# A change to a kernel

A Trainium2 kernel in raw Bass. Each change is traced through the code before it is run; then its result is given, and at the end why.

## The inputs

From the reference program:

~~~python
kernel_name = 'mk_xattn_ffn_d2_seqx_r8_9ba844'
~~~

The reference program's inputs, by name, type and shape:

~~~text
x: float32 [16, 128, 128]
ctx_768: float32 [16, 128, 96]
L0_xattn_Wq: float32 [128, 128]
L0_xattn_bq: float32 [128]
L0_xattn_Wk: float32 [96, 128]
L0_xattn_bk: float32 [128]
L0_xattn_Wv: float32 [96, 128]
L0_xattn_bv: float32 [128]
L0_ffn_Wg: float32 [128, 8]
L0_ffn_W1: float32 [8, 128, 256]
L0_ffn_W2: float32 [8, 256, 128]
L1_xattn_Wq: float32 [128, 1024]
L1_xattn_Wk: float32 [96, 1024]
L1_xattn_Wv: float32 [96, 1024]
L1_xattn_Wo: float32 [1024, 128]
L1_xattn_bo: float32 [128]
L1_ffn_gate_wi: float32 [128, 512]
L1_ffn_gate_bi: float32 [512]
L1_ffn_gate_wo: float32 [512, 128]
L1_ffn_gate_bo: float32 [128]
L1_ffn_exp_wi: float32 [8, 128, 512]
L1_ffn_exp_bi: float32 [8, 512]
L1_ffn_exp_wo: float32 [8, 512, 128]
L1_ffn_exp_bo: float32 [8, 128]
~~~

## The kernel

This version passes the check below. Parts that the changes do not touch are left out, as marked.

~~~python
from contextlib import ExitStack
import concourse.bass as bass
from concourse import mybir
F32 = mybir.dt.float32
BF16 = mybir.dt.bfloat16
I32 = mybir.dt.int32
U32 = mybir.dt.uint32
ALU = mybir.AluOpType
ACT = mybir.ActivationFunctionType
AX = mybir.AxisListType
P = 128
B = 16
TD = 96
GT = 4
G = B // GT
N = GT * P
HEADS, DH = 16, 64
PAIRS = HEADS // 2
E8 = 8
F0 = 256 // P
F1 = 512 // P
EPS = 1e-5
SLOTS = 2 * P
SELU_SCALE = 1.0507009873554805
SELU_ALPHA = 1.6732632423543772
LN_ALPHA = 0.5147757231540873
def stretch(ap, axis, n):
    return ap.broadcast_to([n if k == axis else m for k, m in enumerate(ap.shape)])
def build(nc, x, ctxT, Wq0, bq0, Wk0, bk0, Wv0, bv0, Wg, W1, W2, Wq1, Wk1, Wv1, Wo1, bo1,
          gwi, gbi, gwo, gbo, ewi, ebi, ewo, ebo, out):
    with ExitStack() as stack:
        def sb(name, shape, dt=F32):
            return stack.enter_context(nc.sbuf_tensor(name, shape, dt))
        sems = {}
        def sem(name):
            if name not in sems:
                sems[name] = stack.enter_context(nc.semaphore(name))
            return sems[name]
        def wait(eng, name, n):
            if not isinstance(n, int) or n > 0:
                eng.wait_ge(sem(name), n)
# ... lines 42 to 51 left out
        wk1, wv1 = sb("wk1", [TD, PAIRS, P]), sb("wv1", [TD, PAIRS, P])
        bo1r = sb("bo1r", [P, P])
        gwis, gwos = sb("gwis", [P, F1, P]), sb("gwos", [P, F1, P])
        gbic, gbor = sb("gbic", [P, F1]), sb("gbor", [P, P])
# ... lines 56 to 59 left out
        before = sb("before", [P, P])
# ... lines 61 to 72 left out
        ctxb = [sb(f"ctxb{i}", [TD, P]) for i in range(2)]
# ... lines 74 to 92 left out
        hidD = [[h[:, F0 * i:F0 * (i + 1), :].rearrange("p a n -> p (a n)") for h in hid for i in range(2)],
                [pb[:, i, :, :].rearrange("p a n -> p (a n)") for i in range(F1)]]
        top = sb("top", [P, GT, 8])
        topi = sb("topi", [P, GT, 8], U32)
# ... lines 97 to 100 left out
        glog = [sb(f"glog{i}", [P, GT, P]) for i in range(2)]
        w0 = sb("w0", [P, B, E8])
        w_e = sb("w_e", [P, B, E8])
        topD, topiD = sb("topD", [P, B, 8]), sb("topiD", [P, B, 8], U32)
        topfD = sb("topfD", [P, B, 2])
        needed = sb("needed", [P, B])
# ... lines 107 to 116 left out
        xc = sb("xc", [P, SLOTS])
        wc3 = sb("wc3", [P, 2, 3, E8])
        wc, wcs, wcT = sb("wc", [P, 2, E8]), sb("wcs", [P, 2, E8]), sb("wcT", [E8, 2, P])
        yacc = sb("yacc", [P, 2, P])
        rest, rest_p = sb("rest", [P, 2 * P]), sb("rest_p", [P, P])
        ps = [stack.enter_context(nc.psum_tensor(f"ps{i}", [P, GT, P], F32)) for i in range(8)]
        block = stack.enter_context(nc.Block())
        def tile(t, buffer, n=1):
            return buffer[:, t:t + n, :] if isinstance(t, int) else buffer[:, bass.ds(t, n), :]
        def gate_chunk(n):
            g, f = n // F1, (0, 2, 3, 1)[n % F1]
            return g, f, ps[F1 * (g % 2) + f]
        def chunk_buffer(buffers, n):
            return buffers[n % 2][:, F0 * (n // 2 % 2):F0 * (n // 2 % 2 + 1), :]
        class Chain:
            def __init__(self, eng, name):
                self.eng, self.sem = eng, sem(name)
                self.base, self.n = 0, 0
            def link(self, instruction, carried=False):
                self.n += 1
                instruction.then_inc(self.sem, 1)
                self.eng.wait_ge(self.sem, self.base + self.n)
                if carried and not isinstance(self.base, int):
                    carry_wait(self.eng)
            def loop(self, i, step):
                self.before, self.start = (self.base, self.n), self.n
                self.base = self.base + i * step
                self.step = step
            def end(self, turns):
                assert self.n - self.start == self.step, self.n - self.start
                self.base, self.n = self.before[0] + turns * self.step, self.before[1]
        def carry_wait(eng):
            if eng is nc.vector:
                eng.tensor_copy(carrier[:], neghalf[:, 0:1])
            else:
                eng.tensor_tensor(carrier_p[:], neghalf[:, 0:1], neghalf[:, 0:1], ALU.add)
        @block.sync
        def _(sp):
            def load(dst, src, name):
                sp.dma_start(dst, src).then_inc(sem(name), 16)
            xv = x.rearrange("b p d -> p b d")
            cv = ctxT.rearrange("d (b p) -> d b p", b=B)
            for g in range(G):
                load(xs[:, GT * g:GT * (g + 1), :], xv[:, GT * g:GT * (g + 1), :], f"x_in{g}")
                if g == 0:
# ... lines 162 to 166 left out
                    load(bk0c[:], bk0.rearrange("(p a) -> p a", a=1), "a_in")
                    load(bv0r[:], stretch(bv0.rearrange("(a n) -> a n", a=1), 0, P), "a_in")
            load(wg[:], Wg, "b_in")
            load(w1, W1.rearrange("p (e f n) -> p e f n", e=E8, f=F0), "b_in")
            load(w2, W2.rearrange("p (e f n) -> p e f n", e=E8, f=F0), "b_in")
            load(wq1[:], Wq1.rearrange("p (c n) -> p c n", c=PAIRS), "c_in")
            load(wk1[:], Wk1.rearrange("p (c n) -> p c n", c=PAIRS), "c_in")
            load(wv1[:], Wv1.rearrange("p (c n) -> p c n", c=PAIRS), "c_in")
            load(wo1[:], Wo1.rearrange("p (c n) -> p c n", c=PAIRS), "c_in")
            for b in range(2):
                load(ctxb[b][:], cv[:, b, :], f"ctx_in{b}")
            load(bo1r[:], stretch(bo1.rearrange("(a n) -> a n", a=1), 0, P), "c_in")
            load(gwis[:], gwi.rearrange("p (c n) -> p c n", c=F1), "d_in")
            load(gwos[:], gwo.rearrange("p (c n) -> p c n", c=F1), "d_in")
            load(gbic[:], gbi, "d_in")
            load(gbor[:], stretch(gbo.rearrange("(a n) -> a n", a=1), 0, P), "d_in")
            load(ewis[:], ewi.rearrange("p (e f n) -> p e f n", e=E8, f=F1), "e_in")
            load(ewos[:], ewo.rearrange("p (e f n) -> p e f n", e=E8, f=F1), "e_in")
            load(ebic[:], ebi.rearrange("p (e f) -> p e f", e=E8), "e_in")
            load(ebos[:], ebo, "e_in")
            with sp.Fori(0, G - 1) as g:
                sp.wait_ge(sem("A_v"), g + 1)
                load(ctxg[:], cv[:, bass.ds(GT * g + GT, GT), :], "ctxg_in")
            with sp.Fori(0, B // 2 - 1) as i:
                for par in range(2):
                    sp.wait_ge(sem("C_v1"), 2 * i + par + 1)
                    load(ctxb[par][:], cv[:, bass.ds(2 * i + 2 + par, 1), :], f"ctx_in{par}")
            sp.wait_ge(sem("E_count"), 1)
            n_chunks = sp.value_load(nchi[0:1, 0:1], min_val=1, max_val=B // 2)
            ov = out.rearrange("b p d -> p b d")
            for q in range(G):
                sp.wait_ge(sem("E_x"), G * n_chunks + q + 1)
                sp.dma_start(ov[:, GT * q:GT * (q + 1), :], xs[:, GT * q:GT * (q + 1), :]).then_inc(sem("stored"), 16)
            sp.wait_ge(sem("stored"), 16 * G)
        @block.gpsimd
        def _(pool):
            pool.memset(neghalf[:], -0.5).then_inc(sem("filled"), 1)
            pool.memset(var[:], 1.0).then_inc(sem("filled"), 1)
# ... lines 205 to 218 left out
            def power(index):
                pool.wait_ge(sem("ln_var"), index + 1)
                pool.tensor_tensor(rstd[:], var[:], neghalf[:], ALU.pow).then_inc(sem("ln_rstd"), 1)
# ... lines 222 to 224 left out
            def bias(b):
                pool.wait_ge(sem("C_ln"), b + 1)
                pool.tensor_tensor(tile(b, xs), tile(b, xs), bo1r[:].unsqueeze(1), ALU.add)\
                    .then_inc(sem("C_biased"), 1)
            chain = Chain(pool, "pool")
            def keep(d, par, source=xnD):
                pool.wait_ge(sem("C_ln"), d + 5)
                hi, mid, lo = (tile(d, xn3[:, k, :, :]) for k in range(3))
                xd, rp = source[par][:].unsqueeze(1), rest_p[:].unsqueeze(1)
                chain.link(pool.tensor_copy(hi, xd), carried=True)
                chain.link(pool.tensor_tensor(rp, xd, hi, ALU.subtract))
                chain.link(pool.tensor_copy(mid, rp), carried=True)
                chain.link(pool.tensor_tensor(rp, rp, mid, ALU.subtract))
                pool.tensor_copy(lo, rp).then_inc(sem("D_kept"), 1)
                pool.wait_ge(sem("D_kept"), d + 1)
# ... lines 240 to 266 left out
        CONST = 8
        @block.tensor
        def _(pe):
            def mm(dst, lhsT, rhs, start=True, stop=True):
                return pe.matmul(dst, lhsT, rhs, start=start, stop=stop)
            pe.sem_inc(sem("B_y"), 2)
            pe.wait_ge(sem("const"), CONST)
            def a_project_k(n):
                pe.wait_ge(sem("A_ln"), n + 1)
                wait(pe, "B_lshift", n)
                for t in range(GT):
                    last = pe.transpose(ps[6][:, t, :], xng[:, t, :], ident[:])
                last.then_inc(sem("A_tr"), 1)
                pe.wait_ge(sem("ctxg_in"), 16 * n + 16)
                wait(pe, "B_xT", n)
                mm(ps[7][:], wk0[:], ctxg[:]).then_inc(sem("A_k"), 1)
            def a_project_qv(n):
                pe.wait_ge(sem("A_xT"), n + 1)
                mm(ps[6][:], wq0[:], xTg[:]).then_inc(sem("A_q"), 1)
                pe.wait_ge(sem("A_k_out"), n + 1)
                for t in range(GT):
                    last = mm(ps[7][:, t, :], ctxg[:, t, :], wv0[:])
                last.then_inc(sem("A_v"), 1)
            def a_scores(n):
                pe.wait_ge(sem("A_q_out"), n + 1)
                for t in range(GT):
                    last = mm(ps[6][:, t, :], qT[1][:, t, :], kT[1][:, t, :])
                last.then_inc(sem("A_s"), 1)
            def a_transpose(n):
                pe.wait_ge(sem("A_exp"), n + 1)
                pe.wait_ge(sem("A_v_out"), n + 1)
                for t in range(GT):
                    last = pe.transpose(ps[7][:, t, :], prob[0][:, t, :], ident[:])
                last.then_inc(sem("A_ptr"), 1)
            def a_attend(n):
                pe.wait_ge(sem("A_pT"), n + 1)
                for t in range(GT):
                    last = mm(ps[6][:, t, :], probT[0][:, t, :], vA[:, t, :])
                last.then_inc(sem("A_o"), 1)
            def b_transpose(n):
                pe.wait_ge(sem("B_ln"), n + 1)
                for t in range(GT):
                    last = pe.transpose(ps[7][:, t, :], xng[:, t, :], ident[:])
                last.then_inc(sem("B_tr"), 1)
            def b_logits(n):
                pe.wait_ge(sem("B_xT"), n + 1)
                for t in range(GT):
                    last = mm(ps[6][:, t, 0:E8], xTg[:, t, :], wg[:])
                last.then_inc(sem("B_l"), 1)
            def hidden(g, e):
                if e == 0:
                    pe.wait_ge(sem("B_xT_all"), g + 1)
                pe.wait_ge(sem("B_relu"), E8 * g + e + 1)
                for f in range(F0):
                    last = mm(ps[F0 * (e % 2) + f][:], w1[:, e, f, :], tile(GT * g, xT_all, GT))
                    last.then_inc(sem("B_h"), 1)
            def output(g, e):
                pe.wait_ge(sem("B_relu"), 2 + E8 * g + e + 1)
                pe.wait_ge(sem("B_y_out"), E8 * g + e + 1)
                for t in range(GT):
                    for f in range(F0):
                        last = mm(ps[4 + e % 2][:, t, :], hidB[e % 2][f][:, P * t:P * t + P], w2[:, e, f, :],
                                  start=f == 0, stop=f == F0 - 1)
                last.then_inc(sem("B_y"), 1)
            def experts(g, n=None):
                steps = {0: a_project_k, 1: a_project_qv, 2: a_scores, 3: a_transpose, 4: a_attend, 6: b_transpose}
                hidden(g, 0)
                b_logits(g)
                for e in range(E8):
                    if n is None and e == E8 - 2:
                        pe.wait_ge(sem("B_relu"), 2 + E8 * g + e + 1)
                        transpose_x(0, 0, d=False)
                    if e + 1 < E8:
                        hidden(g, e + 1)
                    if n is None and e == E8 - 1:
                        project_q(0, 0)
                    output(g, e)
                    if n is not None and e in steps:
                        steps[e](n)
# ... lines 346 to 350 left out
            for c in range(2):
                for i in range(GT):
                    last = mm(ps[c][:, i, :], wk1[:, GT * c + i, :], ctxb[0][:])
                last.then_inc(sem(f"C_k{c}"), 1)
            for c in range(2):
                mm(ps[2 + c][:], ctxb[0][:], wv1[:, GT * c:GT * (c + 1), :]).then_inc(sem(f"C_v{c}"), 1)
            b_transpose(0)
            pe.wait_ge(sem("b_in"), 16 * 3)
# ... lines 359 to 362 left out
            def gate_hidden(n):
                g, f, bank = gate_chunk(n)
                if n == 0:
                    pe.wait_ge(sem("d_in"), 16 * 4)
                wait(pe, "D_u", n - 2 * F1 + 1)
                if f == 1:
                    wait(pe, "D_glog", g - 1)
                mm(bank[:], gwis[:, f, :], xT_all[:, GT * g:GT * (g + 1), :]).then_inc(sem("D_h"), 1)
            def transposes_p(b, u):
                for a in range(2):
                    pe.wait_ge(sem(f"C_prob{u}{a}"), b + 1)
                    wait(pe, f"C_pT{1 - u}{a}", b if u == 0 else b + 1)
                    for h in range(GT):
                        last = pe.transpose(ps[4 + a][:, h, :], prob[2 * u + a][:, h, :], ident[:])
                    last.then_inc(sem(f"C_ptr{u}{a}"), 1)
            def attend(b, s, u):
                if u == 0:
                    pe.wait_ge(sem("C_v0_out"), b + 1)
                    pe.wait_ge(sem("C_v1_out"), b + 1)
                wait(pe, f"C_hT{u}", b)
                for a in range(2):
                    pe.wait_ge(sem(f"C_pT{u}{a}"), b + 1)
                    for h in range(GT):
                        last = mm(ps[6 + u][DH * a:DH * (a + 1), h, :], v[s][:, 2 * GT * u + 2 * h + a, :],
                                  probT[2 * u + a][:, h, :])
                last.then_inc(sem(f"C_o{u}"), 1)
            def scores(b, s, u):
                if u == 0:
                    for name in ("C_q0_out", "C_q1_out", "C_k0_out", "C_k1_out"):
                        pe.wait_ge(sem(name), b + 1)
                for a in range(2):
                    wait(pe, f"C_exp{1 - u}{a}", b if u == 0 else b + 1)
                for h in range(GT):
                    for a in range(2):
                        last = mm(ps[2 + a][:, h, :], qT[s][DH * a:DH * (a + 1), GT * u + h, :],
                                  kT[s][DH * a:DH * (a + 1), GT * u + h, :])
                last.then_inc(sem(f"C_s{u}"), 1)
            def transpose_x(b, s, d=True, x=True):
                pe.wait_ge(sem("C_ln"), b + 1)
                wait(pe, "C_v0_out", b if x else B)
                if isinstance(b, int) and b == 1:
                    pe.wait_ge(sem("C_q1_out"), 1)
                if not x:
                    wait(pe, "C_xT", b)
                if d:
                    last = pe.transpose(ps[0][:, 1, :], xnD[s][:], ident[:])
                if x:
                    last = pe.transpose(ps[0][:, 0, :], xn[s][:], ident[:])
                last.then_inc(sem("C_xtr"), 1)
            def project_q(b, s):
                pe.wait_ge(sem("C_xT"), b + 1)
                wait(pe, "C_v1_out", b)
                for c, bank in ((0, 1), (1, 0)):
                    for i in range(GT):
                        last = mm(ps[bank][:, i, :], wq1[:, GT * c + i, :], xT[s][:])
                    last.then_inc(sem(f"C_q{c}"), 1)
            def project_k(b, s, n_ctx, after_out):
                pe.wait_ge(sem(f"ctx_in{s}"), n_ctx)
                for c in range(2):
                    bank = c
                    pe.wait_ge(sem(f"C_q{1 - c}_out"), b + 1)
                    if c == 1:
                        wait(pe, "C_x", after_out)
                    for i in range(GT):
                        last = mm(ps[bank][:, i, :], wk1[:, GT * c + i, :], ctxb[s][:])
                    last.then_inc(sem(f"C_k{c}"), 1)
            def project_v(b, s):
                for c in range(2):
                    pe.wait_ge(sem(f"C_k{c}_out"), b + 1)
                    mm(ps[c][:], ctxb[s][:], wv1[:, GT * c:GT * (c + 1), :]).then_inc(sem(f"C_v{c}"), 1)
            def project_out(b, has_next):
                pe.wait_ge(sem("C_hT0"), b + 1)
                pe.wait_ge(sem("C_hT1"), b + 1)
                if has_next:
                    pe.wait_ge(sem("C_q0_out"), b + 3)
                else:
                    pe.wait_ge(sem("C_v1_out"), B)
                    wait(pe, "C_x", b)
                for c in range(PAIRS):
                    last = mm(ps[1][:, 0, :], headsT[:, c, :], wo1[:, c, :], start=c == 0, stop=c == PAIRS - 1)
                last.then_inc(sem("C_out"), 1)
            def body(b, s, n_ctx, first=False, last=False):
                transpose_x(b + 1, 1 - s, d=not isinstance(b, int) or b >= 3, x=not last)
                scores(b, s, 0)
                if not first:
                    transposes_p(b - 1, 1)
                if not last:
                    project_q(b + 1, 1 - s)
                else:
                    pe.wait_ge(sem("C_xT"), B + 1)
                    gate_hidden(0)
                if not first:
                    attend(b - 1, 1 - s, 1)
                transposes_p(b, 0)
                scores(b, s, 1)
                attend(b, s, 0)
                if not first:
                    project_out(b - 1, not last)
                if not last:
                    project_k(b + 1, 1 - s, n_ctx, b)
                    project_v(b + 1, 1 - s)
            experts(G - 1)
            pe.wait_ge(sem("B_y_out"), 2 + E8 * G)
            for b in range(4):
                body(b, b % 2, 16 * (1 + (b + 1) // 2) , first=b == 0)
            with pe.Fori(0, B // 2 - 3) as i:
                body(2 * i + 4, 0, 16 * i + 48)
                body(2 * i + 5, 1, 16 * i + 64)
            body(B - 2, 0, 16 * (B // 2))
            body(B - 1, 1, None, last=True)
            pe.wait_ge(sem("C_exp10"), B)
            gate_hidden(1)
            transposes_p(B - 1, 1)
            pe.wait_ge(sem("C_exp11"), B)
            gate_hidden(2)
# ... lines 478 to 483 left out
            for g in range(G):
                if g + 1 == G - 1:
                    pe.wait_ge(sem("C_ln"), B + 4)
                    pe.wait_ge(sem("D_u"), F1 + 1)
                    for i, source in enumerate((xnD[1], xnD[0], xn[1])):
                        last = pe.transpose(ps[F1][:, i, :], source[:], ident[:])
                    last.then_inc(sem("C_xtr"), 1)
                    pe.wait_ge(sem("C_xT"), B + 2)
                if g + 1 < G:
                    for n in range(F1 * (g + 1), F1 * (g + 2)):
                        gate_hidden(n)
                pe.wait_ge(sem("D_selu"), F1 * (g + 1))
                bank = gate_chunk(F1 * g + F1 - 1)[2]
                for t in range(GT):
                    for f in range(F1):
                        last = mm(bank[:, t, :], hidD[g % 2][f][:, P * t:P * t + P],
                                  gwos[:, f, :], start=f == 0, stop=f == F1 - 1)
                last.then_inc(sem("D_l"), 1)
            pe.wait_ge(sem("E_rowsum"), 1)
            mm(ps[5][:, 0, 0:1], before[:], rowsum[:])
            mm(ps[5][:, 1, 0:1], ones[:], rowsum[:]).then_inc(sem("E_ranked"), 1)
            pe.wait_ge(sem("e_in"), 16 * 4)
            pe.wait_ge(sem("D_kept"), B)
            pe.wait_ge(sem("E_count"), 1)
            n_chunks = pe.value_load(nchi[0:1, 0:1], min_val=1, max_val=B // 2)
            xcb, wcb = ps[6][:, 0:2, :], ps[7][:, 0, 0:2 * 3 * E8].rearrange("p (h k) -> p h k", h=2)
            def transpose_pick(c, q):
                pe.wait_ge(sem("E_xc"), c + 1)
                if q > 0:
                    pe.wait_ge(sem("E_pickT"), G * c + q)
                bank = ps[6][:].rearrange("p t n -> p (t n)").bitcast(BF16).rearrange("p (t h n) -> p t h n", t=GT, h=2)
                for t in range(GT):
                    for h in range(2):
                        last = pe.transpose(bank[:, t, h, :], pick[:, GT * q + t, P * h:P * h + P], identb[:])
                last.then_inc(sem("E_ptr"), 1)
            with pe.Fori(0, n_chunks) as c:
                pe.wait_ge(sem("E_x"), G * (c + 1))
                for t in range(B):
                    if t % GT == 0:
                        pe.wait_ge(sem("E_pick"), G * c + t // GT + 1)
                    for k in range(3):
                        last = mm(xcb, xn3[:, k, t, :], pick[:, t, :], start=t == 0 and k == 0, stop=t == B - 1 and k == 2)
                last.then_inc(sem("E_gx"), 1)
                def hidden(e):
                    for i in range(2):
                        pe.wait_ge(sem("E_u"), 2 * (E8 * c + e) + i + 1)
                        for f in range(2):
                            last = mm(ps[2 * (e % 2) + i][:, 2 * f:2 * f + 2, :], ewis[:, e, 2 * i + f, :], xc[:])
                        last.then_inc(sem("E_h"), 1)
                def output(e):
                    pe.wait_ge(sem("E_hid"), 4 + 2 * (E8 * c + e + 1))
                    pe.wait_ge(sem("E_y_out"), E8 * c + e + 1)
                    for h in range(2):
                        for f in range(F1):
                            last = mm(ps[4 + e % 2][:, h, :], hid[e % 2][:, f, P * h:P * h + P], ewos[:, e, f, :],
                                      start=f == 0, stop=f == F1 - 1)
                    last.then_inc(sem("E_y"), 1)
# ... lines 541 to 575 left out
        def _(act):
            for name, n in (("B_relu", 2), ("E_u", 4)):
                act.sem_inc(sem(name), n)
            def a_project_k(n):
                act.wait_ge(sem("A_tr"), n + 1)
                act.copy(xTg[:], ps[6][:]).then_inc(sem("A_xT"), 1)
                act.wait_ge(sem("A_k"), n + 1)
                act.activation(kT[1][:, 0:GT, :], ps[7][:], ACT.Identity, bias=bk0c[:]).then_inc(sem("A_k_out"), 1)
            def a_project_q(n):
                act.wait_ge(sem("A_q"), n + 1)
                act.activation(qT[1][:, 0:GT, :], ps[6][:], ACT.Identity, bias=bq0c[:]).then_inc(sem("A_q_out"), 1)
            def a_exp(n):
                act.wait_ge(sem("A_shift"), n + 1)
                act.activation(prob[0][:], shifted[0][:], ACT.Exp, scale=P ** -0.5).then_inc(sem("A_exp"), 1)
            def a_copy_pT(n):
                act.wait_ge(sem("A_ptr"), n + 1)
                act.copy(probT[0][:], ps[7][:]).then_inc(sem("A_pT"), 1)
            def b_copy_xT(n):
                act.wait_ge(sem("B_tr"), n + 1)
                act.copy(tile(GT * n, xT_all, GT), ps[7][:]).then_inc(sem("B_xT_all"), 1)
                act.copy(xTg[:], ps[7][:]).then_inc(sem("B_xT"), 1)
            def b_exp(n):
                act.wait_ge(sem("B_lshift"), n + 1)
                act.activation(lg[:], rt1[:], ACT.Exp).then_inc(sem("B_lexp"), 1)
            def relu(g, e):
                act.wait_ge(sem("B_y"), E8 * g + e + 1)
                for f in range(F0):
                    act.wait_ge(sem("B_h"), F0 * (E8 * g + e) + f + 1)
                    last = act.activation(hidB[e % 2][f], ps[F0 * (e % 2) + f][:].rearrange("p t n -> p (t n)"), ACT.Relu)
                last.then_inc(sem("B_relu"), 1)
            def experts(g, n=None):
                steps = {1: a_project_k, 2: a_project_q, 3: a_exp, 4: a_copy_pT, 7: b_copy_xT}
                for e in range(E8):
                    relu(g, e)
                    if n is None and e == E8 - 2:
                        copy_x(0, 0, d=False)
                    if e == 1:
                        b_exp(g)
                    if n is not None and e in steps:
                        steps[e](n)
# ... lines 616 to 618 left out
            for c in range(2):
                act.wait_ge(sem(f"C_k{c}"), 1)
                act.copy(kT[0][:, GT * c:GT * (c + 1), :], ps[c][:]).then_inc(sem(f"C_k{c}_out"), 1)
            for c in range(2):
                act.wait_ge(sem(f"C_v{c}"), 1)
                act.copy(v[0][:, 8 * c:8 * (c + 1), :], ps[2 + c][:].rearrange("p t (h d) -> p (t h) d", d=DH))\
                    .then_inc(sem(f"C_v{c}_out"), 1)
            b_copy_xT(0)
            with act.Fori(0, G - 1) as g:
                experts(g, g + 1)
            def copy_pT(b, u):
                for a in range(2 - u):
                    act.wait_ge(sem(f"C_ptr{u}{a}"), b + 1)
                    wait(act, f"C_o{u}", b)
                    act.copy(probT[2 * u + a][:], ps[4 + a][:]).then_inc(sem(f"C_pT{u}{a}"), 1)
            def exp(b, u):
                for a in range(2):
                    act.wait_ge(sem(f"C_max{u}{a}"), b + 1)
                    wait(act, f"C_ptr{u}{a}", b)
                    for h in range(GT):
                        last = act.activation(prob[2 * u + a][:, h, :], ps[2 + a][:, h, :], ACT.Exp,
                                              bias=nmax[2 * u + a][:, h:h + 1],
                                              accum_out=psum[2 * u + a][:, h:h + 1] if a == 1 else None)
                    last.then_inc(sem(f"C_exp{u}{a}"), 1)
            def copy_x(b, s, d=True, x=True):
                act.wait_ge(sem("C_xtr"), b + 1)
                if d:
                    last = act.copy(tile(b - 4, xT_all), ps[0][:, 1:2, :])
                if x:
                    wait(act, "C_q1", b - 1)
                    last = act.copy(xT[s][:], ps[0][:, 0, :])
                last.then_inc(sem("C_xT"), 1)
            def copy_q(b, s):
                for c, bank in ((0, 1), (1, 0)):
                    act.wait_ge(sem(f"C_q{c}"), b + 1)
                    wait(act, "C_s1", b - 1)
                    act.activation(qT[s][:, GT * c:GT * (c + 1), :], ps[bank][:], ACT.Identity, scale=DH ** -0.5).then_inc(sem(f"C_q{c}_out"), 1)
            def copy_k(b, s):
                act.wait_ge(sem("C_k0"), b + 1)
                wait(act, "C_s1", b - 1)
                act.copy(kT[s][:, 0:GT, :], ps[0][:]).then_inc(sem("C_k0_out"), 1)
            def copy_v(b, s):
                act.wait_ge(sem("C_v0"), b + 1)
                wait(act, "C_o1", b - 1)
                act.copy(v[s][:, 0:8, 0:DH], ps[0][:].rearrange("p t (h d) -> p (t h) d", d=DH)).then_inc(sem("C_v0_out"), 1)
            def copy_heads(b, u):
                act.wait_ge(sem(f"C_o{u}"), b + 1)
                wait(act, "C_out", b)
                act.copy(headsT[:, GT * u:GT * (u + 1), :], ps[6 + u][:]).then_inc(sem(f"C_hT{u}"), 1)
            def body(b, s, first=False, last=False):
                copy_x(b + 1, 1 - s, d=not isinstance(b, int) or b >= 3, x=not last)
                if not first:
                    copy_pT(b - 1, 1)
                exp(b, 0)
                if not first:
                    copy_heads(b - 1, 1)
                if not last:
                    copy_q(b + 1, 1 - s)
                copy_pT(b, 0)
                exp(b, 1)
                if not last:
                    copy_k(b + 1, 1 - s)
                copy_heads(b, 0)
                if not last:
                    copy_v(b + 1, 1 - s)
            experts(G - 1)
            copy_q(0, 0)
            for b in range(4):
                body(b, b % 2, first=b == 0)
            with act.Fori(0, B // 2 - 3) as i:
                body(2 * i + 4, 0)
                body(2 * i + 5, 1)
            body(B - 2, 0)
            body(B - 1, 1, last=True)
            def gate_hidden(n):
                g, f, bank = gate_chunk(n)
                act.wait_ge(sem("D_h"), n + 1)
                wait(act, "D_selu", n - 3)
                bank = bank[:].rearrange("p (a t) n -> p a (t n)", a=2)
                act.activation(chunk_buffer(act_e, n), bank, ACT.Exp, bias=gbica[:, f:f + 1]).then_inc(sem("D_exp"), 1)
                act.activation(chunk_buffer(act_u, n), bank, ACT.Identity, bias=gbic[:, f:f + 1]).then_inc(sem("D_u"), 1)
            act.wait_ge(sem("D_bias"), 1)
            gate_hidden(0)
# ... lines 702 to 704 left out
            for n in range(2, F1 * G):
                if n == F1 * (G - 1):
                    act.wait_ge(sem("C_xtr"), B + 2)
                    act.copy(xT_all[:, B - 3:B, :], ps[F1][:, 0:3, :]).then_inc(sem("C_xT"), 1)
                gate_hidden(n)
            act.wait_ge(sem("E_count"), 1)
            n_chunks = act.value_load(nchi[0:1, 0:1], min_val=1, max_val=B // 2)
            with act.Fori(0, n_chunks) as c:
# ... lines 713 to 724 left out
                def copy_pick(q):
                    act.wait_ge(sem("E_ptr"), G * c + q + 1)
                    bank = ps[6][:].rearrange("p t n -> p (t n)").bitcast(BF16).rearrange("p (t h n) -> p t h n", t=GT, h=2)
                    act.copy(pickT[:, GT * q:GT * (q + 1), :, :], bank).then_inc(sem("E_pickT"), 1)
                for e in range(E8):
                    hidden(e)
# ... lines 731 to 733 left out
        def _(dve):
            chain = Chain(dve, "dve")
            link = chain.link
            def layer_norm(tiles, done, index):
                if not isinstance(index, int):
                    carry_wait(dve)
                for t, (src, _) in enumerate(tiles):
                    last = dve.bn_stats(stats[:, t, :], src)
                link(last, carried=True)
                for t in range(len(tiles)):
                    last = dve.bn_aggr(mv[:, t, :], stats[:, t, :])
                link(last)
                dve.tensor_scalar(var[:, 0:len(tiles)], mv[:, 0:len(tiles), 1], EPS, None, ALU.add).then_inc(sem("ln_var"), 1)
                dve.wait_ge(sem("ln_rstd"), index + 1)
                for t, (src, dst) in enumerate(tiles):
                    last = dve.tensor_scalar(dst, src, mv[:, t, 0:1], rstd[:, t:t + 1], ALU.subtract, ALU.mult)
                last.then_inc(sem(done), 1)
            def shift(bank, k, wait_free, done):
                link(dve.tensor_reduce(smax[k][:], ps[bank][:], AX.X, ALU.max))
                wait_free()
                dve.tensor_tensor(shifted[k][:], ps[bank][:], stretch(smax[k][:].unsqueeze(2), 2, P), ALU.subtract)\
                    .then_inc(sem(done), 1)
            def find_top(values, v=top, i=topi):
                for t in range(GT):
                    last = dve.max(v[:, t, :], values(t))
                link(last, carried=True)
                for t in range(GT):
                    last = dve.max_index(i[:, t, :], v[:, t, :], values(t))
                link(last)
            def place(value, index, r1, r2, r3, n, dst):
                link(dve.tensor_tensor(r3.unsqueeze(2), value[:, :, 0:1], value[:, :, 1:2], ALU.add))
                link(dve.reciprocal(r3, r3))
                link(dve.tensor_tensor(value[:, :, 0:2], value[:, :, 0:2], stretch(r3.unsqueeze(2), 2, 2), ALU.mult))
                eight = stretch(iota[:, 0:E8].unsqueeze(1), 1, n)
                for k, r in ((0, r1), (1, r2)):
                    last = dve.tensor_tensor(r, eight, stretch(index[:, :, k:k + 1], 2, E8), ALU.is_equal)
                link(last)
                for k, r in ((0, r1), (1, r2)):
                    last = dve.tensor_tensor(r, r, stretch(value[:, :, k:k + 1], 2, E8), ALU.mult)
                link(last)
                return dve.tensor_tensor(dst, r1, r2, ALU.add)
            for name, n in (("B_y_out", 2), ("E_hid", 4), ("E_y_out", 2), ("E_x", G)):
                dve.sem_inc(sem(name), n)
            dve.wait_ge(sem("filled"), 2)
            def group(n):
                return [(tile(GT * n + t, xs), xng[:, t:t + 1, :]) for t in range(GT)]
            def a_norm(n):
                wait(dve, "B_tr", n)
                layer_norm(group(n), "A_ln", 2 * n)
            def a_copy_v(n):
                dve.wait_ge(sem("A_v"), n + 1)
                dve.tensor_tensor(vA[:], ps[7][:], stretch(bv0r[:].unsqueeze(1), 1, GT), ALU.add)\
                    .then_inc(sem("A_v_out"), 1)
            def a_shift(n):
                dve.wait_ge(sem("A_s"), n + 1)
                shift(6, 0, lambda: None, "A_shift")
            def a_sum(n):
                dve.wait_ge(sem("A_exp"), n + 1)
                link(dve.tensor_reduce(ssum[0][:], prob[0][:], AX.X, ALU.add))
                link(dve.reciprocal(ssum[0][:], ssum[0][:]))
            def a_add(n):
                dve.wait_ge(sem("A_o"), n + 1)
                for t in range(GT):
                    xt = tile(GT * n + t, xs)
                    last = dve.scalar_tensor_tensor(xt, ps[6][:, t:t + 1, :], ssum[0][:, t:t + 1], xt, ALU.mult, ALU.add)
                last.then_inc(sem("A_x"), 1)
                dve.wait_ge(sem("A_x"), n + 1)
                layer_norm(group(n), "B_ln", 2 * n + 1)
# ... lines 802 to 814 left out
            def experts(g, n=None):
                steps = {1: a_copy_v, 2: a_shift, 3: a_sum, 4: a_add}
                if n is not None:
                    a_norm(n)
                b_route(g)
                for e in range(E8):
                    dve.wait_ge(sem("B_y"), 2 + E8 * g + e + 1)
                    for t in range(GT):
                        xt = tile(GT * g + t, xs)
                        last = dve.scalar_tensor_tensor(xt, ps[4 + e % 2][:, t:t + 1, :], tile(GT * g + t, w0)[:, 0, e:e + 1],
                                                        xt, ALU.mult, ALU.add)
                    last.then_inc(sem("B_y_out"), 1)
                    dve.wait_ge(sem("B_y_out"), 2 + E8 * g + e + 1)
                    if n is not None and e in steps:
                        steps[e](n)
# ... lines 830 to 843 left out
            def norm(b, s, c=True, d=True):
                tiles = []
                if d:
                    wait(dve, "D_kept", b - 3)
                    tiles.append((tile(b - 2, xs), xnD[s][:].unsqueeze(1)))
                if c:
                    tiles.append((tile(b + 2, xs), xn[s][:].unsqueeze(1)))
                wait(dve, "C_xtr", b + 1)
                layer_norm(tiles, "C_ln", 2 * G + b + 2)
            def peak(b, u):
                dve.wait_ge(sem(f"C_s{u}"), b + 1)
                for a in range(2):
                    dve.tensor_reduce(nmax[2 * u + a][:], ps[2 + a][:], AX.X, ALU.max, negate=True)\
                        .then_inc(sem(f"C_max{u}{a}"), 1)
            def copy_pT(b):
                dve.wait_ge(sem("C_ptr11"), b + 1)
                wait(dve, "C_o1", b)
                dve.tensor_copy(probT[3][:], ps[5][:]).then_inc(sem("C_pT11"), 1)
            def sums(b, u):
                dve.wait_ge(sem(f"C_exp{u}0"), b + 1)
                link(dve.tensor_reduce(psum[2 * u][:], prob[2 * u][:], AX.X, ALU.add))
            def normalise(b, u, between=None):
                for a in range(2):
                    if a == 1:
                        if between:
                            between()
                        dve.wait_ge(sem(f"C_exp{u}1"), b + 1)
                    k = 2 * u + a
                    link(dve.reciprocal(psum[k][:], psum[k][:]))
                    dve.tensor_tensor(prob[k][:], prob[k][:], stretch(psum[k][:].unsqueeze(2), 2, P), ALU.mult)\
                        .then_inc(sem(f"C_prob{u}{a}"), 1)
            def copy_k(b, s):
                dve.wait_ge(sem("C_k1"), b + 1)
                wait(dve, "C_s1", b - 1)
                dve.tensor_copy(kT[s][:, GT:2 * GT, :], ps[1][:]).then_inc(sem("C_k1_out"), 1)
            def copy_v(b, s):
                dve.wait_ge(sem("C_v1"), b + 1)
                wait(dve, "C_o1", b - 1)
                dve.tensor_copy(v[s][:, 8:16, 0:DH], ps[1][:].rearrange("p t (h d) -> p (t h) d", d=DH)).then_inc(sem("C_v1_out"), 1)
            def add_out(b):
                dve.wait_ge(sem("C_out"), b + 1)
                dve.wait_ge(sem("C_biased"), b + 1)
                xt = xs[:, b:b + 1, :] if isinstance(b, int) else xs[:, bass.ds(b, 1), :]
                dve.tensor_tensor(xt, ps[1][:, 0:1, :], xt, ALU.add).then_inc(sem("C_x"), 1)
                dve.wait_ge(sem("C_x"), b + 1)
            def body(b, s, first=False, last=False):
                peak(b, 0)
                if not first:
                    copy_pT(b - 1)
                sums(b, 0)
                normalise(b, 0)
                norm(b, s, c=not isinstance(b, int) or b < B - 2, d=not isinstance(b, int) or b >= 2)
                peak(b, 1)
                sums(b, 1)
                if not first:
                    add_out(b - 1)
                normalise(b, 1, None if last else lambda: copy_k(b + 1, 1 - s))
                if not last:
                    copy_v(b + 1, 1 - s)
            experts(G - 1)
            dve.wait_ge(sem("d_in"), 16 * 4)
            dve.tensor_scalar(gbica[:], gbic[:], LN_ALPHA, None, ALU.add).then_inc(sem("D_bias"), 1)
            link(dve.tensor_scalar(needed[:], iota[:, 0:B], SLOTS + 0.5 / B, -0.5 / B, ALU.mult, ALU.add))
            for b in range(4):
                body(b, b % 2, first=b == 0)
            with dve.Fori(0, B // 2 - 3) as i:
                chain.loop(i, 2 * 8)
                body(2 * i + 4, 0)
                body(2 * i + 5, 1)
            chain.end(B // 2 - 3)
            body(B - 2, 0)
            body(B - 1, 1, last=True)
            def gate_selu(n):
                u, e = chunk_buffer(act_u, n), chunk_buffer(act_e, n)
                dve.wait_ge(sem("D_exp"), n + 1)
                link(dve.tensor_scalar(e, e, SELU_ALPHA, -SELU_ALPHA, ALU.min, ALU.add))
                dve.wait_ge(sem("D_u"), n + 1)
                g, f, _ = gate_chunk(n)
                wait(dve, "D_l", g - 1)
                dve.scalar_tensor_tensor(hidD[g % 2][f].rearrange("p (a n) -> p a n", a=F0), u, 0.0, e,
                                         ALU.max, ALU.add).then_inc(sem("D_selu"), 1)
            def gate_top(g):
                dve.wait_ge(sem("D_l"), g + 1)
                dve.scalar_tensor_tensor(glog[g % 2][:], gate_chunk(F1 * g + F1 - 1)[2][:], SELU_SCALE,
                                         stretch(gbor[:].unsqueeze(1), 1, GT), ALU.mult, ALU.add).then_inc(sem("D_glog"), 1)
                dve.wait_ge(sem("D_glog"), g + 1)
                find_top(lambda t: glog[g % 2][:, t, :], topD[:, GT * g:GT * (g + 1), :], topiD[:, GT * g:GT * (g + 1), :])
            gate_selu(0)
            copy_pT(B - 1)
            gate_selu(1)
            norm(B, 0, c=False)
            add_out(B - 1)
            gate_selu(2)
            layer_norm([(tile(B - 1, xs), xn[1][:].unsqueeze(1))], "C_ln", 2 * G + B + 3)
            gate_selu(3)
            for g in range(1, G):
                for f in range(F1):
                    gate_selu(F1 * g + f)
                gate_top(g - 1)
            gate_top(G - 1)
            link(dve.tensor_copy(topfD[:], topiD[:, :, 0:2]))
            dve.tensor_scalar(chosen[:], topfD[:], float(E8), None, ALU.is_lt).then_inc(sem("D_chosen"), 1)
            dve.wait_ge(sem("D_chosen"), 1)
            link(dve.tensor_reduce(flag[:], chosen[:], AX.X, ALU.max))
            dve.tensor_reduce(rowsum[:], flag[:], AX.X, ALU.add).then_inc(sem("E_rowsum"), 1)
            link(dve.tensor_tensor_scan(ranks[:], ones[:, 0:B], flag[:], 0.0, ALU.mult, ALU.add))
            link(dve.tensor_tensor(sum16[:].unsqueeze(2), topD[:, :, 0:1], topD[:, :, 1:2], ALU.add))
            link(dve.reciprocal(sum16[:], sum16[:]))
            dve.tensor_tensor(topD[:, :, 0:2], topD[:, :, 0:2], stretch(sum16[:].unsqueeze(2), 2, 2), ALU.mult)\
                .then_inc(sem("D_weights"), 1)
            dve.wait_ge(sem("E_ranked"), 1)
            link(dve.tensor_scalar(ranks[:], ranks[:], ps[5][:, 0, 0:1], None, ALU.add))
            link(dve.tensor_tensor(pos[:], ranks[:], flag[:], ALU.mult))
            link(dve.tensor_scalar(pos[:], pos[:], -1.0, None, ALU.add))
            def make_pick(tiles):
                for t in tiles:
                    last = dve.tensor_scalar(pick[:, t, :], iotab[:], pos[:, t:t + 1], None, ALU.is_equal)
                    if t % GT == GT - 1:
                        last.then_inc(sem("E_pick"), 1)
# ... lines 963 to 966 left out
            make_pick(range(B))
            eight = stretch(iota[:, 0:E8].unsqueeze(1), 1, B)
            for k in range(2):
                last = dve.tensor_tensor(rt16[:, k, :, :], eight, stretch(topfD[:, :, k:k + 1], 2, E8), ALU.is_equal)
# ... lines 971 to 973 left out
            def split(parts, value, r):
                link(dve.tensor_copy(parts[0], value))
                link(dve.tensor_tensor(r, value, parts[0], ALU.subtract))
                link(dve.tensor_copy(parts[1], r))
                link(dve.tensor_tensor(r, r, parts[1], ALU.subtract))
                return dve.tensor_copy(parts[2], r)
# ... lines 980 to 984 left out
                def selu_half(e, i):
                    dve.wait_ge(sem("E_e"), 2 * (E8 * c + e) + i + 1)
                    ee, u = (buf[e % 2][:, 2 * i:2 * i + 2, :] for buf in (act_e, act_u))
                    link(dve.tensor_scalar(ee, ee, SELU_ALPHA, -SELU_ALPHA, ALU.min, ALU.add))
                    dve.scalar_tensor_tensor(hid[e % 2][:, 2 * i:2 * i + 2, :], u, 0.0, ee, ALU.max, ALU.add)\
                        .then_inc(sem("E_hid"), 1)
                def add(e):
                    dve.wait_ge(sem("E_y"), E8 * c + e + 1)
                    for h in range(2):
                        last = dve.scalar_tensor_tensor(yacc[:, h, :], ps[4 + e % 2][:, h, :], wcs[:, h, e:e + 1],
                                                        yacc[:, h, :], ALU.mult, ALU.add)
                    last.then_inc(sem("E_y_out"), 1)
                    dve.wait_ge(sem("E_y_out"), 2 + E8 * c + e + 1)
# ... lines 998 to 1023 left out
_OUT = (B, P, P)
def kernel(**inputs):
# ... lines 1026 to 1046 left out
    for name, w in laid.items():
        w = np.ascontiguousarray(w)
        arrays[f"in_{name}"] = w
        args.append(nc.dram_tensor(f"in_{name}", w.shape, mybir.dt.from_np(w.dtype), kind="ExternalInput").ap())
    args.append(nc.dram_tensor("out_x", _OUT, F32, kind="ExternalOutput").ap())
# ... lines 1052 to 1055 left out
~~~

## The check

Each version is built for the chip and then run in the instruction-level simulator with its race detector on. The run must end, and the outputs must be finite and agree with the reference within bounds. A version can fail by a data race, a semaphore race, a deadlock, NaN or inf, wrong values, a read of memory that it has not written, or a refusal by the build. The simulator fills memory that was never written with NaN and refuses most reads of bytes that still belong to an earlier tile.

## Change 1, to the kernel above

~~~diff
--- before.py
+++ after.py
@@ -189,6 +189,7 @@
                 load(ctxg[:], cv[:, bass.ds(GT * g + GT, GT), :], "ctxg_in")
             with sp.Fori(0, B // 2 - 1) as i:
                 for par in range(2):
+                    sp.wait_ge(sem("C_k1"), 2 * i + par + 1)
                     sp.wait_ge(sem("C_v1"), 2 * i + par + 1)
                     load(ctxb[par][:], cv[:, bass.ds(2 * i + 2 + par, 1), :], f"ctx_in{par}")
             sp.wait_ge(sem("E_count"), 1)
@@ -402,6 +403,8 @@
                 wait(pe, "C_v0_out", b if x else B)
                 if isinstance(b, int) and b == 1:
                     pe.wait_ge(sem("C_q1_out"), 1)
+                if isinstance(b, int) and b == 2:
+                    pe.wait_ge(sem("C_k0_out"), 2)
                 if not x:
                     wait(pe, "C_xT", b)
                 if d:
@@ -426,10 +429,11 @@
                     for i in range(GT):
                         last = mm(ps[bank][:, i, :], wk1[:, GT * c + i, :], ctxb[s][:])
                     last.then_inc(sem(f"C_k{c}"), 1)
-            def project_v(b, s):
+            def project_v(b, s, first_bank=0):
                 for c in range(2):
-                    pe.wait_ge(sem(f"C_k{c}_out"), b + 1)
-                    mm(ps[c][:], ctxb[s][:], wv1[:, GT * c:GT * (c + 1), :]).then_inc(sem(f"C_v{c}"), 1)
+                    if first_bank == 0:
+                        pe.wait_ge(sem(f"C_k{c}_out"), b + 1)
+                    mm(ps[first_bank + c][:], ctxb[s][:], wv1[:, GT * c:GT * (c + 1), :]).then_inc(sem(f"C_v{c}"), 1)
             def project_out(b, has_next):
                 pe.wait_ge(sem("C_hT0"), b + 1)
                 pe.wait_ge(sem("C_hT1"), b + 1)
@@ -453,16 +457,23 @@
                     gate_hidden(0)
                 if not first:
                     attend(b - 1, 1 - s, 1)
+                else:
+                    pe.wait_ge(sem("ctx_in1"), 16)
+                    project_v(b + 1, 1 - s, first_bank=6)
+                    pe.wait_ge(sem("B_y_out"), 2 + E8 * G)
                 transposes_p(b, 0)
                 scores(b, s, 1)
+                if first:
+                    for c in range(2):
+                        pe.wait_ge(sem(f"C_v{c}_out"), b + 2)
                 attend(b, s, 0)
                 if not first:
                     project_out(b - 1, not last)
                 if not last:
                     project_k(b + 1, 1 - s, n_ctx, b)
-                    project_v(b + 1, 1 - s)
+                    if not first:
+                        project_v(b + 1, 1 - s)
             experts(G - 1)
-            pe.wait_ge(sem("B_y_out"), 2 + E8 * G)
             for b in range(4):
                 body(b, b % 2, 16 * (1 + (b + 1) // 2) , first=b == 0)
             with pe.Fori(0, B // 2 - 3) as i:
@@ -498,7 +509,8 @@
                     for f in range(F1):
                         last = mm(bank[:, t, :], hidD[g % 2][f][:, P * t:P * t + P],
                                   gwos[:, f, :], start=f == 0, stop=f == F1 - 1)
-                last.then_inc(sem("D_l"), 1)
+                    if t % 2 == 1:
+                        last.then_inc(sem("D_l"), 1)
             pe.wait_ge(sem("E_rowsum"), 1)
             mm(ps[5][:, 0, 0:1], before[:], rowsum[:])
             mm(ps[5][:, 1, 0:1], ones[:], rowsum[:]).then_inc(sem("E_ranked"), 1)
@@ -657,10 +669,10 @@
                 act.wait_ge(sem("C_k0"), b + 1)
                 wait(act, "C_s1", b - 1)
                 act.copy(kT[s][:, 0:GT, :], ps[0][:]).then_inc(sem("C_k0_out"), 1)
-            def copy_v(b, s):
+            def copy_v(b, s, bank=0):
                 act.wait_ge(sem("C_v0"), b + 1)
                 wait(act, "C_o1", b - 1)
-                act.copy(v[s][:, 0:8, 0:DH], ps[0][:].rearrange("p t (h d) -> p (t h) d", d=DH)).then_inc(sem("C_v0_out"), 1)
+                act.copy(v[s][:, 0:8, :], ps[bank][:].rearrange("p t (h d) -> p (t h) d", d=DH)).then_inc(sem("C_v0_out"), 1)
             def copy_heads(b, u):
                 act.wait_ge(sem(f"C_o{u}"), b + 1)
                 wait(act, "C_out", b)
@@ -674,12 +686,14 @@
                     copy_heads(b - 1, 1)
                 if not last:
                     copy_q(b + 1, 1 - s)
+                if first:
+                    copy_v(b + 1, 1 - s, bank=6)
                 copy_pT(b, 0)
                 exp(b, 1)
                 if not last:
                     copy_k(b + 1, 1 - s)
                 copy_heads(b, 0)
-                if not last:
+                if not first and not last:
                     copy_v(b + 1, 1 - s)
             experts(G - 1)
             copy_q(0, 0)
@@ -753,11 +767,11 @@
                 wait_free()
                 dve.tensor_tensor(shifted[k][:], ps[bank][:], stretch(smax[k][:].unsqueeze(2), 2, P), ALU.subtract)\
                     .then_inc(sem(done), 1)
-            def find_top(values, v=top, i=topi):
-                for t in range(GT):
+            def find_top(values, v=top, i=topi, n=GT):
+                for t in range(n):
                     last = dve.max(v[:, t, :], values(t))
                 link(last, carried=True)
-                for t in range(GT):
+                for t in range(n):
                     last = dve.max_index(i[:, t, :], v[:, t, :], values(t))
                 link(last)
             def place(value, index, r1, r2, r3, n, dst):
@@ -876,10 +890,10 @@
                 dve.wait_ge(sem("C_k1"), b + 1)
                 wait(dve, "C_s1", b - 1)
                 dve.tensor_copy(kT[s][:, GT:2 * GT, :], ps[1][:]).then_inc(sem("C_k1_out"), 1)
-            def copy_v(b, s):
+            def copy_v(b, s, bank=1):
                 dve.wait_ge(sem("C_v1"), b + 1)
                 wait(dve, "C_o1", b - 1)
-                dve.tensor_copy(v[s][:, 8:16, 0:DH], ps[1][:].rearrange("p t (h d) -> p (t h) d", d=DH)).then_inc(sem("C_v1_out"), 1)
+                dve.tensor_copy(v[s][:, 8:16, :], ps[bank][:].rearrange("p t (h d) -> p (t h) d", d=DH)).then_inc(sem("C_v1_out"), 1)
             def add_out(b):
                 dve.wait_ge(sem("C_out"), b + 1)
                 dve.wait_ge(sem("C_biased"), b + 1)
@@ -892,13 +906,15 @@
                     copy_pT(b - 1)
                 sums(b, 0)
                 normalise(b, 0)
+                if first:
+                    copy_v(b + 1, 1 - s, bank=7)
                 norm(b, s, c=not isinstance(b, int) or b < B - 2, d=not isinstance(b, int) or b >= 2)
                 peak(b, 1)
                 sums(b, 1)
                 if not first:
                     add_out(b - 1)
                 normalise(b, 1, None if last else lambda: copy_k(b + 1, 1 - s))
-                if not last:
+                if not first and not last:
                     copy_v(b + 1, 1 - s)
             experts(G - 1)
             dve.wait_ge(sem("d_in"), 16 * 4)
@@ -919,15 +935,18 @@
                 link(dve.tensor_scalar(e, e, SELU_ALPHA, -SELU_ALPHA, ALU.min, ALU.add))
                 dve.wait_ge(sem("D_u"), n + 1)
                 g, f, _ = gate_chunk(n)
-                wait(dve, "D_l", g - 1)
+                wait(dve, "D_l", 2 * (g - 1))
                 dve.scalar_tensor_tensor(hidD[g % 2][f].rearrange("p (a n) -> p a n", a=F0), u, 0.0, e,
                                          ALU.max, ALU.add).then_inc(sem("D_selu"), 1)
-            def gate_top(g):
-                dve.wait_ge(sem("D_l"), g + 1)
-                dve.scalar_tensor_tensor(glog[g % 2][:], gate_chunk(F1 * g + F1 - 1)[2][:], SELU_SCALE,
-                                         stretch(gbor[:].unsqueeze(1), 1, GT), ALU.mult, ALU.add).then_inc(sem("D_glog"), 1)
-                dve.wait_ge(sem("D_glog"), g + 1)
-                find_top(lambda t: glog[g % 2][:, t, :], topD[:, GT * g:GT * (g + 1), :], topiD[:, GT * g:GT * (g + 1), :])
+            def gate_top(g, first=0, n=GT):
+                dve.wait_ge(sem("D_l"), 2 * g + (first + n) // 2)
+                some = slice(first, first + n)
+                dve.scalar_tensor_tensor(glog[g % 2][:, some, :], gate_chunk(F1 * g + F1 - 1)[2][:, some, :], SELU_SCALE,
+                                         stretch(gbor[:].unsqueeze(1), 1, n), ALU.mult, ALU.add)\
+                    .then_inc(sem("D_glog"), 1)
+                dve.wait_ge(sem("D_glog"), g + 1 + first // 2)
+                tiles = slice(GT * g + first, GT * g + first + n)
+                find_top(lambda t: glog[g % 2][:, first + t, :], topD[:, tiles, :], topiD[:, tiles, :], n)
             gate_selu(0)
             copy_pT(B - 1)
             gate_selu(1)
@@ -940,7 +959,8 @@
                 for f in range(F1):
                     gate_selu(F1 * g + f)
                 gate_top(g - 1)
-            gate_top(G - 1)
+            gate_top(G - 1, 0, GT // 2)
+            gate_top(G - 1, GT // 2, GT // 2)
             link(dve.tensor_copy(topfD[:], topiD[:, :, 0:2]))
             dve.tensor_scalar(chosen[:], topfD[:], float(E8), None, ALU.is_lt).then_inc(sem("D_chosen"), 1)
             dve.wait_ge(sem("D_chosen"), 1)
~~~

### Trace

1. The hunks, in order.
- sp: adds `sp.wait_ge(sem("C_k1"), 2 * i + par + 1)` before each reload of `ctxb[par]`.
- `transpose_x`: for b == 2, waits `C_k0_out` >= 2.
- `project_v`: takes `first_bank`; when it is not 0, the `C_k{c}_out` wait is dropped and banks 6 and 7 are written.
- PE `body`, first only: `ctx_in1` wait, `project_v` into ps[6]/ps[7], then the `B_y_out` wait, moved here from before the loop. Waits on `C_v{c}_out` come before `attend`. The late `project_v` goes for b = 0.
- PE gate output: `D_l` is incremented at t = 1 and t = 3.
- ACT `copy_v`: bank argument, `v[s][:, 0:8, :]`, moved earlier for b = 0.
- `find_top`: count n.
- DVE `copy_v`: the same, with bank 7, placed after `normalise(b, 0)`.
- `gate_selu`: waits `2 * (g - 1)`. `gate_top`: takes first and n. The last call is split into two halves.

2. sp. Does the reload of `ctxb[1]` with batch 3 overtake a reader? For b = 1 V now precedes K, so `C_v1` = 2 no longer implies that K has read `ctxb[1]`. At i = 0, par = 1 both waits ask for 2; K's second half carries the second `C_k1`. At i = 3, par = 0 both ask for 7, and at i = 6, par = 1 both ask for 14 of 16. The added wait closes it.

3. The early write of ps[6] and ps[7]. Who used them last?
- ps[6] holds the logits of group 3, read by `b_route(3)` on DVE (partly left out). The read must precede DVE's expert additions. `output(3, 7)` waits `B_y_out` >= 8*3+7+1 = 32, which is 2 initial plus 30 additions, six of them in group 3. `b_route(g)` precedes those on DVE, and their operand `w0` depends on its result.
- ps[7] holds `b_transpose(3)`, copied by `b_copy_xT(3)`; `b_logits(3)` waited `B_xT` >= 4, the increment on the second copy.
- Both banks are free before `project_v(1)`. `ctx_in1` >= 16 supplies `ctxb[1]`.

4. The moved `B_y_out` wait. Which writes slipped ahead of it?
- `transpose_x(1)` writes ps[0], after `C_q1_out` >= 1.
- `scores(0, 0, 0)` writes ps[2] and ps[3]. Their last readers are the relus of e = 7, and `output(3, 7)` waited `B_relu` >= 2+24+7+1 = 34, the last one.
- `project_q(1)` writes ps[1] then ps[0]. `scores` waited `C_q0_out` >= 1 and `C_xT` >= 2 covers the transposed tile.
- ps[4] and ps[5], which DVE still reads, are first written by `transposes_p(0, 0)`, after `B_y_out` >= 2+32 = 34, the final value.
The move is covered.

5. Reuse after the V copies. `attend(0, 0, 0)` writes ps[6] and `attend(0, 0, 1)` in body 1 writes ps[7]; the new waits ask `C_v0_out` and `C_v1_out` >= 2, the prologue's 1 plus one. Body 1's `transpose_x(2)` writes ps[0], last read by `copy_k(1)`; `C_k0_out` >= 2 covers it. `project_q(2)` writes ps[1], last read by DVE's `copy_k(1)`; `C_v1_out` >= 2 no longer proves that, but `scores(1, 1, 0)` comes earlier on PE and waits `C_k1_out` >= 2. All of that closes.

6. The `v` slices. Does `:` change the shape? The prologue already writes `v[0][:, 8 * c:8 * (c + 1), :]` from a `d=DH` rearrangement, so the last extent is DH. The buffer declaration is left out, but this line fixes the extent.

7. Deadlock in body 0?
- PE: transpose, scores 0, project_q, project_v, `B_y_out`, transposes_p, scores 1, V waits, attend, project_k.
- ACT: copy_x, exp 0, copy_q, copy_v, copy_pT, exp 1, copy_k, heads.
- DVE: peak 0, sums, normalise 0, copy_v, norm, peak 1, sums, normalise 1 with copy_k.
DVE's `copy_v` needs `C_v1`, which PE issues without needing anything after `normalise`. PE's `transposes_p` needs `C_prob00` and `C_prob01`, both set before that copy. PE's `project_k` precedes both `copy_k` calls and waits only `C_q` outputs, already due. No cycle appears.

8. Counts of `D_l` and `D_glog`. After group g, `D_l` is 2g+2. `gate_selu` for g = 2 asks 2 and for g = 3 asks 4, so reuse of `hidD[g % 2]` is right. `gate_top(0)` asks 2; `gate_top(2)` asks 6; the final halves ask 7 and 8. `D_glog` waits are 1, 2, 3, 4, 5, with five increments. `gate_hidden` asks 1 for group 2 and 2 for group 3, reached by full-width calls. `find_top` covers topD tiles 12:14 and 14:16. The counts agree.

9. What runs beside the first final half? For g = 3 the bank is `gate_chunk(15)`: g = 3, f = 1, `ps[F1 * (g % 2) + f]` = ps[5]. PE increments `D_l` to 7 on the last matmul of t = 1:

`if t % 2 == 1: last.then_inc(sem("D_l"), 1)`

PE then issues eight more matmuls (t = 2, 3 and f = 0..3) into ps[5][:, 2:4, :], with no wait between. On 7, DVE starts `scalar_tensor_tensor(glog[1][:, 0:2, :], ps[5][:, 0:2, :], ...)`. A tile is 128 fp32 = 512 bytes and the four tiles make one 2 KiB bank, so the columns are disjoint but the bank and all four quadrants are the same.

10. Does anything order those accesses? The wait for 8 comes only before the second half, after the first half has read and `find_top` has linked. PE waits on nothing from DVE inside the t loop, its `D_selu` >= 16 wait having passed earlier. The Trainium skill's PSUM page states that a TensorE write and a VectorE read of one bank and quadrant at once raise a collision error, disjoint columns included, and that the hardware does not arbitrate. So `D_l` >= 7 orders the bytes but not the bank.

11. Is the same overlap met for earlier groups? They wait 2g+2, the second increment, and read the whole bank once PE has finished it. PE's next write there is `gate_hidden` with f = 1, behind `D_glog`. Only the final split exposes a bank in use, and the overlap follows directly from the semaphore position: eight matmuls remain when DVE is released.

12. Weighing. The early V projection, the moved wait and the counters are ordered by the lines quoted. The fault left is the unordered sharing of ps[5] between PE writes for t = 2, 3 and DVE's read of t = 0, 1. The forecast is a PSUM bank conflict reported as a data race; the remaining doubt is whether disjoint columns of one bank count for the detector.

Verdict before the run: it fails with a data race (chance of passing: 24 in 100).

### Result

The version failed with a data race.

~~~text
PsumBankConflict: PSUM bank conflict (core 0): DVE READ(ps5) and the earlier PE WRITE(ps5) both use PSUM bank 5, partitions 0-31, and nothing orders them: the earlier instruction is PE instruction #1736 and engine DVE is only synchronized with PE instructions through #1728.
Prior Instruction I-1772 :  PE Matmult out=[dt.float32@ps5_set+384:[[512, 128], [1, 128]]] in=[dt.float32@gwos_set+384:[[512, 128], [1, 128]], dt.float32@pb_set+1920:[[4096, 128], [1, 128]]] start_tensor_calc=False stop_tensor_calc=True tile_size=(128, 128) tile_position=(0, 0)  update:S[D_l]++1
Current Instruction I-4468 : DVE TensorScalarPtr wait:S[D_l]>=7 out=[dt.float32@glog1_set:[[512, 128], [1, 256]]] in=[dt.float32@ps5_set:[[512, 128], [1, 256]], 1.0507009873554805, dt.float32@gbor_set:[[128, 128], [0, 2], [1, 128]]] op0=AluOpType.mult reverse0=False op1=AluOpType.add reverse1=False apply_transpose=False is_tensor_scalar_addr=False is_scalar_tensor_tensor=True is_tensor_tensor_scan=False negate_second_output=False  update:S[D_glog]++1
~~~

## Trying a fix

Steps 9 and 10 found this: I-1772, PE #1736, writes ps5+384 (t = 3), while I-4468, released by D_l>=7, is ordered only through #1728, eight matmuls earlier. The repair needs a second bank for t = 2, 3; ps[4] is free after D_selu >= 16, and the split stays.

~~~diff
--- before.py
+++ after.py
@@ -507,4 +507,6 @@
                 bank = gate_chunk(F1 * g + F1 - 1)[2]
                 for t in range(GT):
+                    if g == G - 1 and t == GT // 2:
+                        bank = gate_chunk(F1 * g)[2]
                     for f in range(F1):
                         last = mm(bank[:, t, :], hidD[g % 2][f][:, P * t:P * t + P],
@@ -942,5 +944,6 @@
                 dve.wait_ge(sem("D_l"), 2 * g + (first + n) // 2)
                 some = slice(first, first + n)
-                dve.scalar_tensor_tensor(glog[g % 2][:, some, :], gate_chunk(F1 * g + F1 - 1)[2][:, some, :], SELU_SCALE,
+                bank = gate_chunk(F1 * g if first else F1 * g + F1 - 1)[2]
+                dve.scalar_tensor_tensor(glog[g % 2][:, some, :], bank[:, some, :], SELU_SCALE,
                                          stretch(gbor[:].unsqueeze(1), 1, n), ALU.mult, ALU.add)\
                     .then_inc(sem("D_glog"), 1)
~~~

PE now finishes ps[5] at D_l = 7 and writes t = 2, 3 into ps[4], which DVE reads only at 8. ACT's reads of ps[4] for chunk 12 precede its D_u, hence D_selu >= 16. Later PE writes there follow E_rowsum, issued after both halves are read. Counts and space are unchanged; the remaining risk is a fault in the later phase that this stop hid. Chance of passing: 90 in 100.

The patched version passed the check.

The run confirms the bank split: it passed in the simulator, though the patched version was not run on a chip. The patch cures the fault and adds no wait. PE may still write t = 2, 3 while DVE reads t = 0, 1, now in different banks, so the early half of `gate_top` is kept. It gives up only the single-bank layout of group 3's logits. No other printed place needs mending.

## Why change 1 failed

The rule is in the message and in the Trainium skill's PSUM page: a TensorE write and a VectorE read of one bank × quadrant at once collide, disjoint columns included. Before the change, the single increment after t = 3 and the wait for `g + 1` let DVE read only a finished bank. A chip can be harmed too where the two accesses overlap in time: the hardware does not arbitrate, and colliding readers mostly get wrong data.

The trace in hindsight. Steps 9 and 10 decided it, with the right cause and the right count of eight matmuls.

Step 7 is false in "waits only `C_q` outputs": `project_k` also waits `ctx_in1` for 16 there, already met, so no deadlock follows.

Step 11 is false for group 2 in "PE's next write there is `gate_hidden` with f = 1, behind `D_glog`". Group 2's bank is ps[1] and no group 4 exists; the next printed PE write there is the expert `hidden(0)`, after PE's `E_rowsum` wait, so it is still ordered.

Step 3 calls `b_route` partly left out, but none of its body is printed, so what it reads and that `w0` depends on it could not be checked there. The result settles step 12's doubt: disjoint columns of one bank do count. The patched version passed, so no second fault showed.

To carry over. When a change signals a consumer after part of a PSUM bank is written, check whether TensorE, or any other engine than the consumer, may still access that bank and quadrant, other columns included; a semaphore that orders the bytes does not order the bank.
